# A change to a kernel

A Trainium2 kernel in raw Bass. Each change is traced through the code before it is run; then its result is given, and at the end why.

## The inputs

The reference program's inputs, by name, type and shape:

~~~text
x: float32 [32, 128, 128]
ctx_1024: float32 [32, 128, 128]
mask_BxSxS2_bf0: bool [32, 128, 128]
L0_attn_wq: float32 [1024, 128]
L0_attn_bq: float32 [1024]
L0_attn_wk: float32 [1024, 128]
L0_attn_bk: float32 [1024]
L0_attn_wv: float32 [1024, 128]
L0_attn_bv: float32 [1024]
L0_attn_wo: float32 [128, 1024]
L0_attn_bo: float32 [128]
L0_xattn_Wq: float32 [128, 128]
L0_xattn_bq: float32 [128]
L0_xattn_Wk: float32 [128, 128]
L0_xattn_bk: float32 [128]
L0_xattn_Wv: float32 [128, 128]
L0_xattn_bv: float32 [128]
L0_xattn_Wo: float32 [128, 128]
L0_xattn_bo: float32 [128]
L0_ffn_gamma: float32 [128]
L0_ffn_beta: float32 [128]
L0_ffn_Wr: float32 [128, 8]
L0_ffn_br: float32 [8]
L0_ffn_W1: float32 [8, 128, 512]
L0_ffn_b1: float32 [8, 512]
L0_ffn_W2: float32 [8, 512, 128]
L0_ffn_b2: float32 [8, 128]
L1_xattn_wq: float32 [128, 128]
L1_xattn_bq: float32 [128]
L1_xattn_wk: float32 [128, 128]
L1_xattn_bk: float32 [128]
L1_xattn_wv: float32 [128, 128]
L1_xattn_bv: float32 [128]
L1_xattn_wo: float32 [128, 128]
L1_xattn_bo: float32 [128]
L1_ffn_Wg: float32 [128, 16]
L1_ffn_bg: float32 [16]
L1_ffn_W1: float32 [16, 128, 512]
L1_ffn_b1: float32 [16, 512]
L1_ffn_W2: float32 [16, 512, 128]
L1_ffn_b2: float32 [16, 128]
~~~

## The kernel

This version passes the check below. Parts that the changes do not touch are left out, as marked.

~~~python
import concourse.bass as bass
from concourse import mybir
from contextlib import ExitStack
F32 = mybir.dt.float32
F16 = mybir.dt.float16
BF16 = mybir.dt.bfloat16
U32 = mybir.dt.uint32
I32 = mybir.dt.int32
U8 = mybir.dt.uint8
ALU = mybir.AluOpType
ACT = mybir.ActivationFunctionType
AX = mybir.AxisListType
P = 128
B = 32
S = 128
D = 128
H = 16
QUAD = 4
NQUAD = B // QUAD
UNITS = 4
HU = H // UNITS
LN_EPS = 1e-5
E0, E1 = 8, 16
F = 512
CAP1 = S * B // E1
WIDE = 256
# ... lines 27 to 35 left out
def attention_pass(nc, tag, src, dst, w, k, ctx_src=None, mask_src=None, scale=1.0):
    own = ctx_src is None
    masked = own or mask_src is not None
    DH = 64 if own else 8
    DV = DH + 1
    NC = 8 if own else 4
    NP = 20 if own else 9
    NQK = 2 * NC
    NST = 3
    sems = []
    with ExitStack() as ctx:
        def sb(name, shape, dt):
            return ctx.enter_context(nc.sbuf_tensor(f"{tag}_{name}", shape, dt))
        def sem(name):
            sems.append(nc.alloc_semaphore(f"{tag}_{name}"))
            return sems[-1]
        held = {e: sem(f"held_{e}") for e in ("sp", "pool", "dve")}
# ... lines 53 to 63 left out
        WN = {"q": NC * P, "k": NC * P, "v": H * DH, "o": (H * DH // P) * D}
# ... lines 65 to 67 left out
        wh = {n: sb(f"w{n}h", [P, WN[n]], F16) for n in names}
        wl = {n: sb(f"w{n}l", [P, WN[n]], F16) for n in names}
        stage = [sb(f"stage{i}", [P, max(WN.values())], F32) for i in range(NST)]
        bias = sb("bias", [P, 4 if own else 2, NC], F32)
# ... lines 72 to 89 left out
        else:
            cin = [sb(f"cin{i}", [P, QUAD, D], F32) for i in range(2)]
            ch, cl = sb("ch", [P, QUAD * S], F16), sb("cl", [P, QUAD * S], F16)
            high = [sb(f"high{i}", [P, QUAD * S], F16) for i in range(2)]
# ... lines 94 to 116 left out
        prj = [ps("proj0"), ps("proj1")]
        avp = ps("attended")
        msc = ps("misc")
        s_const, s_wh, s_wl = sem("const"), sem("w_high"), sem("w_low")
        s_stage = [sem(f"stage{i}") for i in range(NST)]
# ... lines 122 to 196 left out
        count = lambda events: sum(e[0] in MISC for e in events)
# ... lines 198 to 218 left out
        def low_weights(eng, ops, unit, g):
            eng.wait_ge(s_exp, unit + 1)
            wait(eng, s_av, unit - 3)
            ops.tensor_tensor(pl[g][:], pf[g % 2][:], ph[g][:], ALU.subtract).then_inc(s_plow, 1)
# ... lines 223 to 231 left out
        def _(sp):
# ... lines 233 to 239 left out
            def load_weights(n):
                name = names[n]
                if n >= NST:
                    sp.wait_ge(s_wl, n - NST + 1)
                sp.dma_start(stage[n % NST][:, 0:WN[name]], w[name]).then_inc(s_stage[n % NST], 16)
            load_weights(0)
            for to, frm in consts:
                sp.dma_start(to, frm).then_inc(s_const, 16)
# ... lines 248 to 303 left out
        def _(pe):
# ... lines 305 to 318 left out
            def handle(what, n, par, b, g, m):
# ... lines 320 to 332 left out
                elif what == "piece":
# ... lines 334 to 338 left out
                    if own and g < NQK:
                        c = slice((g // 2) * P, (g // 2 + 1) * P)
                        for t, name in enumerate((("q", "qs"), ("k", "ks"))[g % 2]):
                            wait(pe, s_proj_free, 2 * f + (t - 1))
                            three(prj[t][:], wh[name][:, c], wl[name][:, c], xh[:], xl[:], True, True).then_inc(s_proj, 1)
# ... lines 344 to 360 left out
                elif what == "scores":
                    if g == 0 and bb == 0:
                        if own:
                            pe.wait_ge(s_qklo, NQK * (n + 2))
                        else:
                            pe.wait_ge(s_proj_free, NP * (n + 1) + NQK)
                            pe.wait_ge(s_kblock, 16 * HU * (n + 2))
# ... lines 368 to 451 left out
                elif what == "out":
                    for c in range(no):
                        mm = three(msc[:, 0:D], attTh[:, c, :], attTl[:, c, :], wh["o"][:, c * D:(c + 1) * D],
                                   wl["o"][:, c * D:(c + 1) * D], c == 0, c == no - 1)
# ... lines 456 to 458 left out
        def _(act):
            for n, name in enumerate(names):
                act.wait_ge(s_stage[n % NST], 16 * (n // NST + 1))
                nc.scalar.copy(wh[name][:], stage[n % NST][:, 0:WN[name]]).then_inc(s_wh, 1)
            act.wait_ge(s_ready, 1)
            def handle(what, n, par, b, g, m):
# ... lines 465 to 467 left out
                if what in ("xT", "ctxT"):
                    act.wait_ge(s_misc, m + 1)
                    nc.scalar.copy((xh if what == "xT" else ch)[:], msc[:]).then_inc(s_misc_hi, 1)
                elif what == "maxT":
                    act.wait_ge(s_misc, m + 1)
                    nc.scalar.copy(maxT[bb % 2][:], msc[:, 0:P // 2].bitcast(BF16))\
# ... lines 474 to 476 left out
                elif what == "piece":
                    f = NP * (n + 1) + g
                    kk = NQK * (n + 1) + g
                    if own and 1 <= g <= NQK:
                        act.wait_ge(s_full, kk)
                        p = g - 1
                        nc.scalar.copy(qkh[1 - par][p % 2][:, p // 2, :], full[p % 2][:]).then_inc(s_qkhi, 1)
                    if own and g >= NQK:
                        for t in range(2):
                            act.wait_ge(s_proj, 2 * f + (t + 1))
                            last = nc.scalar.copy(vh[1 - par][:, g - NQK, 8 * t:8 * t + 8, 0:DH],
                                                  prj[t][:].rearrange("p (h d) -> p h d", d=DH))
                            last.then_inc(s_proj_hi, 1)
                    if not own:
                        act.wait_ge(s_proj, f + 1)
                        if g < NQK:
                            wait(act, s_proj_free, f - 1)
                            nc.scalar.activation(high[g % 2][:], prj[g % 2][:], ACT.Identity,
                                                 bias=low_bias[:, g % 2, g // 2:g // 2 + 1],
                                                 scale=low_rows[:, g % 2:g % 2 + 1]).then_inc(s_proj_hi, 1)
                        else:
                            nc.scalar.copy(vh[1 - par][:, :, :, 0:DH],
                                           prj[0][:].rearrange("p (b h d) -> p b h d", b=QUAD, d=DH))\
# ... lines 500 to 506 left out
                elif what == "attT":
# ... lines 508 to 510 left out
                    nc.scalar.copy(attTh[:, c:c + n_, :], msc[:, 0:n_ * P].rearrange("p (c t) -> p c t", c=n_))\
# ... lines 512 to 518 left out
        def _(pool):
# ... lines 520 to 522 left out
            for i in range(2):
                nc.gpsimd.memset(vh[i][:, :, :, DH:DV], 1.0)
                nc.gpsimd.memset(vl[i][:, :, :, DH:DV], 0.0).then_inc(s_link, 1)
# ... lines 526 to 532 left out
            def split(row, bb):
# ... lines 534 to 537 left out
                x = negmax[bb % 2][:].rearrange("p (u j) -> p u j", u=UNITS)
                part = [max3[bb % 2][:, :, HU * t:HU * t + HU] for t in range(NSPLIT)]
                nc.gpsimd.tensor_copy(part[0], x).then_inc(s_link, 1)
                pool.wait_ge(s_link, at + 1)
                nc.gpsimd.tensor_tensor(part[1], x, part[0], ALU.subtract).then_inc(s_split, 1)
            def handle(what, n, par, b, g, m):
                row = 4 * n + b
                if what == "piece" and own:
                    f = NP * (n + 1) + g
                    kk = NQK * (n + 1) + g
                    if 2 <= g < NQK + 2:
                        p = g - 2
                        pool.wait_ge(s_qkhi, kk - 1)
                        nc.gpsimd.tensor_tensor(qkl[1 - par][p % 2][:, p // 2, :], full[p % 2][:],
                                                qkh[1 - par][p % 2][:, p // 2, :], ALU.subtract)\
# ... lines 553 to 559 left out
                if what == "piece" and g == NP - 3:
# ... lines 561 to 572 left out
                if what == "low" and not masked:
# ... lines 574 to 583 left out
        def _(dve):
            nconst = 7 + (3 if own else 1)
            dve.wait_ge(s_const, 16 * nconst)
# ... lines 587 to 591 left out
            no = H * DH // P
# ... lines 593 to 595 left out
            if not own:
                for t in range(2):
                    link(nc.vector.tensor_scalar(low_bias[:, t, :], bias[:, t, :], low_rows[:, t:t + 1], None,
                                                 ALU.mult))
            for n, name in enumerate(names):
                dve.wait_ge(s_wh, n + 1)
                nc.vector.tensor_tensor(wl[name][:], stage[n % NST][:, 0:WN[name]], wh[name][:],
                                        ALU.subtract).then_inc(s_wl, 1)
# ... lines 604 to 606 left out
            dve.wait_ge(s_wl, len(names))
            dve.sem_inc(s_ready, 1)
            def handle(what, n, par, b, g, m, hi):
                if what == "low" and masked:
# ... lines 611 to 614 left out
                if what in ("xT", "ctxT"):
                    dve.wait_ge(s_misc_hi, hi + 1)
                    h, l = (xh, xl) if what == "xT" else (ch, cl)
                    nc.vector.tensor_tensor(l[:], msc[:], h[:], ALU.subtract).then_inc(s_misc_free, 1)
                elif what == "piece":
                    f = NP * (n + 1) + g
                    kk = NQK * (n + 1) + g
                    if own and g < NQK:
                        wait(dve, s_full, kk - 1)
                        for t, table in enumerate((cos, sin)):
                            dve.wait_ge(s_proj, 2 * f + (t + 1))
                            nc.vector.scalar_tensor_tensor(
                                out=rot[g % 2][t][:], in0=prj[t][:], scalar=bias[:, 2 * (g % 2) + t, g // 2:g // 2 + 1],
                                in1=table[:], op0=ALU.add, op1=ALU.mult).then_inc(s_proj_free, 1)
                    elif own:
                        for t in range(2):
                            dve.wait_ge(s_proj_hi, 8 * (n + 1) + (2 * (g - NQK) + t + 1))
                            nc.vector.tensor_tensor(vl[1 - par][:, g - NQK, 8 * t:8 * t + 8, 0:DH],
                                                          prj[t][:].rearrange("p (h d) -> p h d", d=DH),
                                                          vh[1 - par][:, g - NQK, 8 * t:8 * t + 8, 0:DH],
                                                    ALU.subtract).then_inc(s_proj_free, 1)
                    elif g < NQK:
                        dve.wait_ge(s_proj_hi, f + 1)
                        if g == 1:
                            wait(dve, s_kblock, 16 * HU * (n + 1))
                        ins = nc.vector.scalar_tensor_tensor(
                            out=krows[:, g // 2].rearrange("p b t -> p (b t)") if g % 2 else qk[1 - par][:, g // 2, :],
                            in0=prj[g % 2][:], scalar=bias[:, g % 2, g // 2:g // 2 + 1], in1=high[g % 2][:],
                            op0=ALU.add, op1=ALU.subtract).then_inc(s_proj_free, 1)
                    else:
                        dve.wait_ge(s_proj_hi, f + 1)
                        nc.vector.tensor_tensor(vl[1 - par][:, :, :, 0:DH],
                                                prj[0][:].rearrange("p (b h d) -> p b h d", b=QUAD, d=DH),
                                                vh[1 - par][:, :, :, 0:DH], ALU.subtract).then_inc(s_proj_free, 1)
                elif what == "scores":
# ... lines 650 to 652 left out
                    nc.vector.tensor_reduce(negmax[bb % 2][:, HU * seat(g):HU * seat(g) + HU],
                                            scp[g % 2][:].rearrange("p (h t) -> p h t", h=HU),
                                            AX.X, ALU.max, negate=True).then_inc(s_max, 1)
                elif what == "attend":
                    if own or g == 3:
                        dve.wait_ge(s_av, unit + 1)
                        v = avp[:, 0:NA * DV].rearrange("p (h d) -> p h d", d=DV)
                        nc.vector.reciprocal(recip[:], v[:, :, DH]).then_inc(s_rec, 1)
                        dve.wait_ge(s_rec, (unit if own else row) + 1)
                        i = g % 2 if own else bb % 2
                        nc.vector.tensor_tensor(att[i][:], v[:, :, 0:DH],
                                                recip[:].unsqueeze(2).to_broadcast([P, NA, DH]), ALU.mult)\
                            .then_inc(s_norm, 1)
                elif what == "attT":
# ... lines 667 to 669 left out
                    nc.vector.tensor_tensor(attTl[:, c:c + n_, :], msc[:, 0:n_ * P].rearrange("p (c t) -> p c t", c=n_),
                                            attTh[:, c:c + n_, :], ALU.subtract).then_inc(s_misc_free, 1)
# ... lines 672 to 681 left out
                elif what == "norm":
# ... lines 683 to 686 left out
                    nc.vector.tensor_scalar(xout[q][:, bb, :], ysum[:], mv[:, 0:1], rstd[:], ALU.subtract,
# ... lines 688 to 701 left out
                    H_OPEN + H_FIRST + H_STEP * (NQUAD - 2))
            walk_hi()
    release_semaphores(nc, sems)
def cross_attention_pass(nc, tag, src, ctx_src, dst, w, k, scale, mask_src=None):
    masked = mask_src is not None
    DH, DV = 8, 9
# ... lines 708 to 714 stand in the diff
        def sb(name, shape, dt):
            return ctx.enter_context(nc.sbuf_tensor(f"{tag}_{name}", shape, dt))
        def many(count, name, shape, dt):
            return [sb(f"{name}{i}", shape, dt) for i in range(count)]
        def ps(name, width=512):
            return ctx.enter_context(nc.psum_tensor(f"{tag}_{name}", [P, width], F32))
        def sem(name):
            sems.append(nc.alloc_semaphore(f"{tag}_{name}"))
            return sems[-1]
        ident, ident4 = sb("ident", [P, P], F32), sb("ident4", [P, QUAD * P], BF16)
        sel = sb("sel", [P, HU, P], BF16)
        bias, vbias, expo = sb("bias", [P, 2], F32), sb("vbias", [P, 1], F32), sb("expo", [P, QUAD], F32)
        vbias_b, obias, obias4 = sb("vbias_b", [P, P], F32), sb("obias", [P, D], F32), sb("obias4", [P, QUAD, D], F32)
        names = ("q", "k", "v", "o")
        stage = {n: sb(f"stage_{n}", [P, P], F32) for n in names}
        wh = {n: sb(f"w{n}h", [P, P], F16) for n in names}
        wl = {n: sb(f"w{n}l", [P, P], F16) for n in names}
# ... lines 732 to 738 stand in the diff
        max2, maxT = many(2, "max2", [P, UNITS, 32], BF16), many(2, "maxT", [P, P], BF16)
        pf = many(3, "pf", [P, HU * P], F32)
        ph, pl = many(4, "ph", [P, HU * P], F16), many(4, "pl", [P, HU * P], F16)
        recip, att = sb("recip", [P, H], F32), many(2, "att", [P, H, DH], F32)
        attTh, attTl = sb("attTh", [P, P], F16), sb("attTl", [P, P], F16)
        stats, mv = sb("stats", [P, 6], F32), many(2, "mv", [P, QUAD, 2], F32)
        veps, rstd = many(2, "veps", [P, QUAD], F32), many(2, "rstd", [P, QUAD], F32)
        if masked:
            rawmask, addmask = many(2, "rawmask", [P, QUAD, P], U8), many(2, "addmask", [P, QUAD, P], BF16)
        scp = ps("scores", 1024)
        stp = [ps(f"scoresT{i}") for i in range(3)]
        prj, avp, msc = ps("proj"), ps("attended"), ps("misc")
        s_const, s_wh, s_wl, s_vb, s_obp, s_ob = (sem(n) for n in ("const", "w_high", "w_low", "vbias_b", "obias_ps",
                                                                   "obias4"))
        s_w = {n: sem(f"w_{n}") for n in names}
        s_more = sem("more_const")
        s_zero, s_ones = sem("qk_zeroed"), sem("v_ones")
        s_xin, s_cin, s_min, s_qk, s_out = ([sem(f"{n}{i}") for i in range(2)] for n in ("x_in", "ctx_in", "mask_in",
                                                                                             "qk_laid", "x_out"))
        s_prj, s_hi, s_lo = sem("proj_ps"), sem("proj_high"), sem("proj_low")
        s_S, s_max, s_half, s_split = sem("scores_ps"), sem("max"), sem("max_high"), sem("max_split")
        s_mT, s_mTs, s_T, s_exp, s_pl = sem("maxT_ps"), sem("maxT"), sem("scoresT_ps"), sem("exp"), sem("p_low")
        s_av, s_rec, s_att, s_aT, s_ah, s_al = (sem(n) for n in ("attended_ps", "reciprocal", "att", "attT_ps", "attT_high",
                                                                 "attT_low"))
# ... lines 763 to 765 left out
        FIRST, LAST = -25, NU + 18
        steps = range(FIRST, LAST + 1)
# ... lines 768 to 770 left out
        def late(eng, sem_, value):
            if value > 0:
                eng.wait_ge(sem_, value)
        def prep(s):
            return [(p, i) for p, lag in ((XT, -25), (Q, -22), (CT, -19), (K, -16), (V, -13))
# ... lines 776 to 778 left out
        def _(sp):
# ... lines 780 to 782 left out
                sp.dma_start(xin[q % 2][:], src[QUAD * q:QUAD * q + QUAD].rearrange("b t d -> t b d")).then_inc(s_xin[q % 2], 16)
            def load_ctx(q):
                late(sp, s_prj, NPRJ * (q - 2) + CT + 1)
                sp.dma_start(cin[q % 2][:], ctx_src[QUAD * q:QUAD * q + QUAD].rearrange("b t d -> t b d"))\
                  .then_inc(s_cin[q % 2], 16)
            def load_mask(q):
# ... lines 789 to 801 stand in the diff
            sp.dma_start(ident4[:], k["ident4"]).then_inc(s_const, 16)
            for n in names[0:2]:
                sp.dma_start(stage[n][:], w[n]).then_inc(s_w[n], 16)
            load_ctx(0)
            for n in names[2:4]:
                sp.dma_start(stage[n][:], w[n]).then_inc(s_w[n], 16)
            for to, frm in ((sel[:], k["sel"]), (vbias[:], w["vbias"]), (expo[:], k["expo4"]),
                            (obias[:], w["obias"].partition_broadcast(P))):
# ... lines 810 to 823 stand in the diff
                    load_ctx(q)
                    if masked:
                        load_mask(q)
                q = at(s, 34, 16, NQUAD)
                if q is not None:
                    sp.wait_ge(s_ln, q + 1)
# ... lines 830 to 834 left out
        def _(pe):
# ... lines 836 to 844 left out
            def project(p, q):
                late(pe, s_lo, NPRJ * q + p)
                if p == XT or p == CT:
                    pe.wait_ge((s_xin if p == XT else s_cin)[q % 2], 16 * (q // 2 + 1))
                    t = (xin if p == XT else cin)[q % 2]
                    for b in range(QUAD):
                        mm = nc.tensor.transpose(prj[:, b * P:(b + 1) * P], t[:, b, :], ident[:])
                elif p == V:
                    for b in range(QUAD):
                        c = slice(b * S, (b + 1) * S)
                        mm = three(prj[:, c], ch[:, c], cl[:, c], wh["v"][:], wl["v"][:], True, True)
                else:
                    n, a, l = ("q", xh, xl) if p == Q else ("k", ch, cl)
                    mm = three(prj[:], wh[n][:], wl[n][:], a[:], l[:], True, True)
                mm.then_inc(s_prj, 1)
            def scores(pair):
                r, a = divmod(pair, 2)
                q, b = divmod(r, QUAD)
                if a == 0 and b == 0:
                    pe.wait_ge(s_qk[q % 2], 16 * NREL * (q // 2 + 1))
# ... lines 865 to 868 left out
                if masked:
                    for t in range(2):
                        nc.tensor.matmul(scp[:, 512 * t:512 * t + 512], ident4[:, 0:P],
                                         addmask[q % 2][:, b, :].unsqueeze(1).to_broadcast([P, HU, P]),
                                         start=True, stop=False, skip_group_check=True)
                for g in range(HU):
                    for t in range(2):
                        rows = slice(32 * (2 * a + t), 32 * (2 * a + t) + 32)
                        mm = nc.tensor.matmul(scp[:, 512 * t + P * g:512 * t + P * g + P], qt[q % 2][rows, g, cols],
                                              kt[q % 2][rows, g, cols], start=not masked and g == 0, stop=True,
                                              skip_group_check=True)
                mm.then_inc(s_S, 1)
            def turned_scores(u):
                r, j = divmod(u, UNITS)
# ... lines 883 to 888 left out
                rows = slice(32 * j, 32 * j + 32)
                return [(stp[u % 3][:, g * P:(g + 1) * P], kt[q % 2][rows, g, cols], qt[q % 2][rows, g, cols],
                         not masked and g == 0) for g in range(HU)]
            def subtract_max(u):
                r, j = divmod(u, UNITS)
                if j == 0:
                    pe.wait_ge(s_mTs, r + 1)
                rows = slice(32 * j, 32 * j + 32)
                return [(stp[u % 3][:, g * P:(g + 1) * P], sel[rows, g, :], maxT[r % 2][rows, :]) for g in range(HU)]
            pe.wait_ge(s_const, 48)
            for s in steps:
                if s == -22:
# ... lines 901 to 911 stand in the diff
                u1, u2 = at(s, -1, 1, NU), at(s, -2, 1, NU)
                subtract = subtract_max(u1) if u1 is not None else [None] * HU
                product = turned_scores(u2) if u2 is not None else [None] * HU
                for minus, prod in zip(subtract, product):
                    if prod:
                        out, lhs, rhs, first = prod
# ... lines 918 to 924 left out
                if u is not None:
                    r, j = divmod(u, UNITS)
                    q, b = divmod(r, QUAD)
                    if j == 0:
                        late(pe, s_att, r)
                        if b == 0:
                            pe.wait_ge(s_lo, NPRJ * (q + 1))
                    pe.wait_ge(s_pl, u + 1)
                    for g in range(HU):
                        h = HU * j + g
# ... lines 935 to 938 left out
                r = at(s, -3, UNITS, B)
# ... lines 940 to 944 left out
                r = at(s, 7, UNITS, B)
# ... lines 946 to 953 left out
                for p, q in prep(s):
                    project(p, q)
                r = at(s, 10, UNITS, B)
                if r is not None:
                    pe.wait_ge(s_al, r + 1)
                    take_misc((s_y, r + 1))
# ... lines 960 to 970 stand in the diff
                    late(act, s_T, UNITS * (r - 1))
                    nc.scalar.copy(maxT[r % 2][:], msc[:, 0:P // 2].bitcast(BF16)).then_inc(s_mTs, 1)
                r = at(s, 8, UNITS, B)
                if r is not None:
                    act.wait_ge(s_aT, r + 1)
                    nc.scalar.copy(attTh[:], msc[:, 0:P]).then_inc(s_ah, 1)
# ... lines 977 to 983 left out
                for p, q in prep(s - 1):
                    act.wait_ge(s_prj, NPRJ * q + p + 1)
                    if p == XT or p == CT:
                        nc.scalar.copy((xh if p == XT else ch)[:], prj[:]).then_inc(s_hi, 1)
                    elif p == V:
                        late(act, s_av, 4 * UNITS * (q - 1))
                        nc.scalar.copy(vh[q % 2][:, :, :, 0:DH], prj[:].rearrange("p (b h d) -> p b h d", b=QUAD, d=DH))\
                            .then_inc(s_hi, 1)
# ... lines 992 to 1004 stand in the diff
                nc.gpsimd.memset(max2[i][:], 0.0).then_inc(s_ones, 1)
            pool.wait_ge(s_ones, 6)
            pool.wait_ge(s_more, 16 * 4)
            for s in steps:
                u = at(s, 1, 1, NU)
                if u is not None:
                    pool.wait_ge(s_exp, u + 1)
                    late(pool, s_av, u - 3)
                    nc.gpsimd.tensor_tensor(pl[u % 4][:], pf[u % 3][:], ph[u % 4][:], ALU.subtract).then_inc(s_pl, 1)
                r = at(s, -4, UNITS, B)
                if r is not None:
                    pool.wait_ge(s_max, 2 * r + 2)
                    late(pool, s_mT, r - 1)
                    high, low = (max2[r % 2][:, :, HU * part:HU * part + HU] for part in range(2))
                    nc.gpsimd.tensor_copy(high, negmax[r % 2][:]).then_inc(s_half, 1)
                    pool.wait_ge(s_half, r + 1)
                    nc.gpsimd.tensor_tensor(low, negmax[r % 2][:], high, ALU.subtract).then_inc(s_split, 1)
                q = at(s, -12, 16, NQUAD)
                if q is not None and masked:
                    pool.wait_ge(s_min[q % 2], 16 * (q // 2 + 1))
                    late(pool, s_T, 4 * UNITS * (q - 1))
# ... lines 1026 to 1034 left out
                q = at(s, 26, 16, NQUAD)
                if q is not None:
                    pool.wait_ge(s_mv, QUAD * (q + 1))
                    late(pool, s_ln, q - 1)
                    nc.gpsimd.tensor_scalar(veps[q % 2][:], mv[q % 2][:, :, 1], LN_EPS, None, ALU.add).then_inc(s_ve, 1)
                    pool.wait_ge(s_ve, q + 1)
# ... lines 1041 to 1055 stand in the diff
                    v = avp[:, 0:H * DV].rearrange("p (h d) -> p h d", d=DV)
                    nc.vector.reciprocal(recip[:], v[:, :, DH]).then_inc(s_rec, 1)
                    dve.wait_ge(s_rec, r + 1)
                    late(dve, s_aT, r - 1)
                    nc.vector.tensor_tensor(att[r % 2][:], v[:, :, 0:DH], recip[:].unsqueeze(2).to_broadcast([P, H, DH]),
                                            ALU.mult).then_inc(s_att, 1)
# ... lines 1062 to 1070 left out
                r = at(s, 8, UNITS, B)
                if r is not None:
                    dve.wait_ge(s_ah, r + 1)
                    nc.vector.tensor_tensor(attTl[:], msc[:, 0:P], attTh[:], ALU.subtract).then_inc(s_al, 1)
                r = at(s, 11, UNITS, B)
# ... lines 1076 to 1081 left out
                r = at(s, 12, UNITS, B)
# ... lines 1083 to 1087 left out
                y = at(s, 13, UNITS, B)
# ... lines 1089 to 1092 left out
                for b in range(QUAD):
                    q = at(s, 27 + 2 * b, 16, NQUAD)
                    if q is not None:
# ... lines 1096 to 1098 left out
                        ins = nc.vector.tensor_scalar(xout[q % 2][:, b, :], ysum[q % 2][:, b, :], mv[q % 2][:, b, 0:1],
                                                      rstd[q % 2][:, b:b + 1], ALU.subtract, ALU.mult)
                        if b == QUAD - 1:
                            ins.then_inc(s_ln, 1)
                for p, q in prep(s - 2):
                    dve.wait_ge(s_hi, NPRJ * q + p + 1)
                    if p == XT or p == CT:
                        high, low = (xh, xl) if p == XT else (ch, cl)
                        nc.vector.tensor_tensor(low[:], prj[:], high[:], ALU.subtract).then_inc(s_lo, 1)
                    elif p == V:
                        late(dve, s_av, 4 * UNITS * (q - 1))
                        nc.vector.tensor_tensor(vl[q % 2][:, :, :, 0:DH],
                                                prj[:].rearrange("p (b h d) -> p b h d", b=QUAD, d=DH),
# ... lines 1112 to 1120 stand in the diff
                        ins = nc.vector.tensor_tensor(obias4[:, b, :], obias[:], msc[:, 0:D], ALU.add)
                    ins.then_inc(s_ob, 1)
    release_semaphores(nc, sems)
def mixture_pass(nc, tag, src, dst, w, k, slots, results, experts, top, tiles, width, normed=False, cap=None):
    E, NF, NT, W = experts, F // P, tiles, width
    NW = W // P
    planned = cap is None
    NI = S * B // W
    NS = 2 * E
    NX = 4
    NST = 6
    sems = []
    with ExitStack() as ctx:
        def sb(name, shape, dt):
            return ctx.enter_context(nc.sbuf_tensor(f"{tag}_{name}", shape, dt))
        def sem(name):
            sems.append(nc.alloc_semaphore(f"{tag}_{name}"))
            return sems[-1]
        def two(name, shape, dt=F32):
            return [sb(f"{name}{i}", shape, dt) for i in range(2)]
        def ps(name):
            return ctx.enter_context(nc.psum_tensor(f"{tag}_{name}", [P, 512], F32))
        held = {e: sem(f"held_{e}") for e in ("sp", "pool", "dve")}
# ... lines 1144 to 1148 left out
        rows = sb("rows", [P, B, D], F32) if normed else x
# ... lines 1150 to 1160 left out
        one, seen, before = (sb(n, [P, E, B], F32) for n in ("one", "seen", "before"))
        count, start = sb("count", [P, E], F32), sb("start", [P, E], F32)
# ... lines 1163 to 1165 left out
        if planned:
            steps, tile_no = sb("steps", [P, 1, NI], F32), sb("tile_no", [P, NT], F32)
# ... lines 1168 to 1170 left out
        w1h, w1l = sb("w1h", [P, E * F], F16), sb("w1l", [P, E * F], F16)
        w2h, w2l = sb("w2h", [P, E * F], F16), sb("w2l", [P, E * F], F16)
        b1, b1h, b1l = sb("b1", [P, E * F // P], F32), sb("b1h", [P, E * F // P], F16), sb("b1l", [P, E * F // P], F16)
        b1p = sb("b1p", [P, E * F], F16)
        ones_w = sb("ones_w", [P, W], F16)
        const = sb("const", [P, E * D], F32)
        stage = [sb(f"stage{i}", [P, F], F32) for i in range(NST)]
        if normed:
            b1c, b1ch, b1cl = (sb(n, [P, E * NF], t) for n, t in (("b1c", F32), ("b1ch", F16), ("b1cl", F16)))
# ... lines 1180 to 1182 left out
        xh, xl = two("xh", [P, W], F16), two("xl", [P, W], F16)
        hh, hl = two("hh", [P, NF * W], F16), two("hl", [P, NF * W], F16)
# ... lines 1185 to 1192 left out
        s_const, s_k, s_ready = sem("const"), sem("dve_step"), sem("ready")
# ... lines 1194 to 1196 left out
        s_hot, s_rank, s_slot, s_blank, s_zero, s_sent = (sem("hot"), sem("ranks_ps"), sem("slots"), sem("blank"),
                                                         sem("zeroed"), sem("rows_sent"))
        s_stage, s_wh, s_wl, s_b1h, s_b1l, s_b1p, s_fill, s_c = (
            [sem(f"stage{i}") for i in range(NST)], sem("w_high"), sem("w_low"), sem("b1_high"), sem("b1_low"), sem("b1_rows"), sem("filled"),
# ... lines 1201 to 1208 left out
        def piece(n):
# ... lines 1210 to 1212 left out
        def late(eng, s, j, back, inc=1):
            if not (isinstance(j, int) and j < back):
                eng.wait_ge(s, inc * (j - (back - 1)))
# ... lines 1216 to 1223 left out
        if planned:
            consts += [(steps[:, 0, :], k["steps"]), (tile_no[:], k["tile_no"])]
        NC = 16 * len(consts)
        ZR = 8 * P
        @block.sync
        def _(sp):
# ... lines 1230 to 1232 left out
            for to, frm in consts:
                sp.dma_start(to, frm).then_inc(s_const, 16)
# ... lines 1235 to 1237 left out
            for r in range(0, NT * W, ZR):
                sp.dma_start(slots[r:r + ZR, :].rearrange("(a p) d -> p a d", p=P),
                             blank[:].to_broadcast([P, 8, D])).then_inc(s_zero, 16)
            for n in range(NS):
                late(sp, s_wl, n, NST)
                sp.dma_start(stage[n % NST][:], piece(n)[0]).then_inc(s_stage[n % NST], 16)
# ... lines 1244 to 1248 left out
            def load(j, i):
                late(sp, s_turn, j, NX)
                sp.dma_start(xg[i][:], slots[bass.ds(j * W, W), :].rearrange("(a p) d -> p a d", p=P))\
                  .then_inc(s_in[i], 16)
            def store(j, i):
                hold(sp, s_y, j + 1, held["sp"])
                sp.dma_start(results[bass.ds(j * W, W), :].rearrange("(a p) d -> p a d", p=P), yo[i][:])\
# ... lines 1256 to 1274 left out
        def _(pe):
            pe.wait_ge(s_const, NC)
            def turn_rows(n):
# ... lines 1278 to 1282 left out
                for b in range(QUAD):
                    mm = nc.tensor.transpose(pX[n % 2][:, b * P:(b + 1) * P], rows[:, 4 * n + b, :], ident[:])
# ... lines 1285 to 1323 left out
            def up(j, i, e):
                pe.wait_ge(s_xl, j + 1)
                late(pe, s_hl, j, 2)
                for c in range(NF):
                    at = c * W
                    o = pH[i][at // 512][:, at % 512:at % 512 + W]
                    v = bass.ds(e * F + c * P, P)
# ... lines 1331 to 1335 left out
            def down(j, i, e):
                pe.wait_ge(s_hl, j + 1)
                late(pe, s_y, j, 2)
                for a in range(NW):
                    o = pY[i][:, a * D:(a + 1) * D]
                    for c in range(NF):
                        r = slice(c * W + a * P, c * W + a * P + P)
                        v = bass.ds((e * NF + c) * D, D)
# ... lines 1344 to 1347 left out
            def experts_of(j, n):
                if not planned:
                    return [j + t for t in range(n)]
                return nc.values_load_multi_w_load_instructions(tile_expert[0:1, bass.ds(j, n)],
# ... lines 1352 to 1377 left out
        def _(act):
            for n in range(NQUAD):
                act.wait_ge(s_T, n + 1)
                late(act, s_logit, n, 2)
                nc.scalar.copy(xT[n % 2][:], pX[n % 2][:]).then_inc(s_Tsb, 1)
            act.wait_ge(s_less, 1)
            nc.scalar.activation(prob[:], prob[:], ACT.Exp).then_inc(s_exp, 1)
            nc.scalar.copy(b1h[:], b1[:]).then_inc(s_b1h, 1)
            if normed:
                nc.scalar.activation(b1ch[:], b1c[:], ACT.Relu).then_inc(s_b1h, 1)
            for n in range(NS):
                act.wait_ge(s_stage[n % NST], 16 * (n // NST) + 16)
                nc.scalar.copy(piece(n)[1], stage[n % NST][:]).then_inc(s_wh, 1)
            def tile(j, i):
                act.wait_ge(s_turn, j + 1)
                late(act, s_H, j, 2)
                nc.scalar.copy(xh[i][:], pT[:, 0:W]).then_inc(s_xh, 1)
# ... lines 1395 to 1412 left out
        def _(pool):
# ... lines 1414 to 1416 left out
            pool.wait_ge(s_const, NC)
# ... lines 1418 to 1435 left out
            pool.wait_ge(s_zero, 16 * (NT * W // ZR))
# ... lines 1437 to 1461 left out
        def _(dve):
# ... lines 1463 to 1471 left out
            dve.wait_ge(s_const, NC)
# ... lines 1473 to 1500 left out
            nc.vector.tensor_tensor(prob[:], prob[:], be(peak[:].unsqueeze(2)), ALU.subtract).then_inc(s_less, 1)
# ... lines 1502 to 1566 left out
            nc.vector.tensor_tensor(b1l[:], b1[:], b1h[:], ALU.subtract).then_inc(s_b1l, 1)
# ... lines 1568 to 1570 left out
            for n in range(NS):
                dve.wait_ge(s_wh, n + 1)
                nc.vector.tensor_tensor(piece(n)[2], stage[n % NST][:], piece(n)[1], ALU.subtract).then_inc(s_wl, 1)
            dve.wait_ge(s_wl, NS)
# ... lines 1575 to 1592 left out
            def tile(j, i):
                dve.wait_ge(s_xh, j + 1)
                nc.vector.tensor_tensor(xl[i][:], pT[:, 0:W], xh[i][:], ALU.subtract).then_inc(s_xl, 1)
# ... lines 1596 to 1639 left out
            def combine(n):
# ... lines 1641 to 1643 left out
                for t in range(top):
                    for b in range(QUAD):
                        sofar = x[:, 4 * n + b, :] if t == 0 else got[i][:, b, 0, :]
                        to = got[i][:, b, 0, :] if t < top - 1 or normed else x[:, 4 * n + b, :]
# ... lines 1648 to 1674 left out
def position_attention_pass(nc, tag, src, dst, k):
    scale = float(D) ** -0.5
    TG = 4
    NG = S // (4 * TG)
    sems = []
    with ExitStack() as ctx:
        def sb(name, shape, dt):
            return ctx.enter_context(nc.sbuf_tensor(f"{tag}_{name}", shape, dt))
        def sem(name):
            sems.append(nc.alloc_semaphore(f"{tag}_{name}"))
            return sems[-1]
# ... lines 1686 to 1691 left out
        top, bias, total, recip = (two(n, [P, TG]) for n in ("top", "bias", "total", "recip"))
# ... lines 1693 to 1696 left out
        s_c, s_T, s_Ts, s_S, s_b, s_e, s_P, s_Ps, s_Y, s_y, s_mv, s_r, s_o, s_st, s_k = (
            sem(n) for n in ("const", "turned", "turned_sb", "scores", "bias", "exp", "p_turned", "p_turned_sb",
# ... lines 1699 to 1701 left out
        def late(eng, s, n, back):
            if n >= back:
                eng.wait_ge(s, n - back + 1)
# ... lines 1705 to 1710 left out
        def _(sp):
            for to, frm in ((ident[:], k["ident"]), (identb[:], k["ident4"][:, 0:P]), (blocks[:], k["blocks"]),
                            (expo[:], k["expo4"])):
                sp.dma_start(to, frm).then_inc(s_c, 16)
# ... lines 1715 to 1725 left out
        def _(pe):
# ... lines 1727 to 1756 left out
        def _(act):
            def turned(n, i):
                act.wait_ge(s_T, n + 1)
                late(act, s_S, n, 2)
                nc.scalar.copy(xT[i][:], xTp[i][:]).then_inc(s_Ts, 1)
# ... lines 1762 to 1770 left out
            def p_turned(n, i):
                act.wait_ge(s_P, n + 1)
                late(act, s_Y, n, 2)
                nc.scalar.copy(pT[i][:], pTp[i][:]).then_inc(s_Ps, 1)
            skewed([(0, turned), (1, exp), (2, p_turned)])
        @block.gpsimd
        def _(pool):
# ... lines 1778 to 1786 left out
        def _(dve):
            steps = [0]
            def link(ins):
                steps[0] += 1
                ins.then_inc(s_k, 1)
                dve.wait_ge(s_k, steps[0])
            def peak(n, i):
# ... lines 1794 to 1796 left out
                nc.vector.tensor_scalar(bias[i][:], top[i][:], -scale, None, ALU.mult).then_inc(s_b, 1)
# ... lines 1798 to 1821 left out
def decoder_kernel(nc, out, **a):
# ... lines 1823 to 1825 left out
    def rows(name, shape=(B, S, D)):
        return nc.dram_tensor(name, shape, F32, kind="Internal").ap()
# ... lines 1828 to 1838 left out
def constants():
# ... lines 1840 to 1864 left out
    c["steps"] = np.tile(np.arange(S * B // WIDE, dtype=np.float32) * WIDE, (P, 1))
    c["tile_no"] = np.tile(np.arange(TILES0, dtype=np.float32), (P, 1))
    at = np.arange(P) // B
# ... lines 1868 to 1887 left out
def attention_layout(own, wq, bq, wk, bk, wv, bv, wo, bo):
    import numpy as np
    rows = rows_own if own else rows_cross
# ... lines 1891 to 1938 left out
~~~

## The check

Each version is built for the chip and then run in the instruction-level simulator with its race detector on. The run must end, and the outputs must be finite and agree with the reference within bounds. A version can fail by a data race, a semaphore race, a deadlock, NaN or inf, wrong values, a read of memory that it has not written, or a refusal by the build. The simulator fills memory that was never written with NaN and refuses most reads of bytes that still belong to an earlier tile.

## Change 1, to the kernel above

~~~diff
--- before.py
+++ after.py
@@ -708,7 +708,7 @@
     WIDTH = QUAD * S
     NU = UNITS * B
     NPRJ = 5
-    NREL = 24
+    NREL = 8
     XT, Q, CT, K, V = range(NPRJ)
     sems = []
     with ExitStack() as ctx:
@@ -732,7 +732,7 @@
         xin, cin = many(2, "xin", [P, QUAD, D], F32), many(2, "cin", [P, QUAD, D], F32)
         xres, ysum, xout = (many(2, n, [P, QUAD, D], F32) for n in ("xres", "ysum", "xout"))
         xh, xl, ch, cl = (sb(n, [P, WIDTH], F16) for n in ("xh", "xl", "ch", "cl"))
-        qnh, qnl, knh, knl = (sb(n, [P, WIDTH], F16) for n in ("qnh", "qnl", "knh", "knl"))
+        qn, kn = sb("qn", [P, 3, WIDTH], F16), sb("kn", [P, 3, WIDTH], F16)
         qt, kt = many(2, "qt", [P, HU, WIDTH], F16), many(2, "kt", [P, HU, WIDTH], F16)
         vh, vl = many(2, "vh", [P, QUAD, H, DV], F16), many(2, "vl", [P, QUAD, H, DV], F16)
         negmax = many(2, "negmax", [P, UNITS, HU], F32)
@@ -789,13 +789,19 @@
                 late(sp, s_mask, q - 1)
                 sp.dma_start(rawmask[q % 2][:], mask_src[QUAD * q:QUAD * q + QUAD].rearrange("b t d -> t b d"))\
                   .then_inc(s_min[q % 2], 16)
-            def lay(q, piece, to, parts):
+            def lay(q, piece, to, frm):
                 sp.wait_ge(s_lo, NPRJ * q + piece + 1)
+                if q < 2:
+                    sp.wait_ge(s_zero, 2 * q + 2)
                 late(sp, s_T, 4 * UNITS * (q - 1))
-                for r, frm in enumerate(parts):
-                    for j in range(UNITS):
-                        sp.dma_start(to[q % 2][32 * j + DH * r:32 * j + DH * r + DH].rearrange("d g t -> d (g t)"),
-                                     frm[32 * j:32 * j + 32]).then_inc(s_qk[q % 2], 16)
+                t = to[q % 2]
+                for j in range(UNITS):
+                    rows, out = frm[32 * j:32 * j + 32], t[32 * j:32 * j + 3 * DH]
+                    step, deep = 3 * WIDTH, HU * WIDTH
+                    sp.dma_start(bass.AP(tensor=out.tensor, offset=out.offset,
+                                         ap=[[DH * deep, 3], [WIDTH, 32], [1, WIDTH]]),
+                                 bass.AP(tensor=rows.tensor, offset=rows.offset,
+                                         ap=[[WIDTH, 3], [step, 32], [1, WIDTH]])).then_inc(s_qk[q % 2], 16)
             load_x(0)
             sp.dma_start(ident[:], k["ident"]).then_inc(s_const, 16)
             sp.dma_start(bias[:], w["bias"]).then_inc(s_const, 16)
@@ -810,14 +816,13 @@
                 sp.dma_start(to, frm).then_inc(s_more, 16)
             if masked:
                 load_mask(0)
-            sp.wait_ge(s_zero, 4)
             for s in steps:
                 q = at(s, -18, 16, NQUAD)
                 if q is not None:
-                    lay(q, Q, qt, (qnh, qnh, qnl))
+                    lay(q, Q, qt, qn)
                 q = at(s, -14, 16, NQUAD)
                 if q is not None:
-                    lay(q, K, kt, (knh, knl, knh))
+                    lay(q, K, kt, kn)
                 q = at(s, -34, 16, NQUAD)
                 if q:
                     load_x(q)
@@ -901,11 +906,11 @@
                     pe.wait_ge(s_wl, 1)
                 elif s == -16:
                     pe.wait_ge(s_wl, 2)
-                    pe.wait_ge(s_more, 16 * 4)
                 elif s == -13:
                     pe.wait_ge(s_wl, 3)
                 elif s == -12:
                     pe.wait_ge(s_wl, 4)
+                    pe.wait_ge(s_more, 16 * 4)
                     pe.wait_ge(s_vb, 1)
                     take_misc((s_ob, 1))
                     nc.tensor.matmul(msc[:, 0:D], vbias_b[:], stage["o"][:], start=True, stop=True).then_inc(s_obp, 1)
@@ -960,11 +965,12 @@
                     three(msc[:, 0:D], attTh[:], attTl[:], wh["o"][:], wl["o"][:], True, True).then_inc(s_o, 1)
         @block.scalar
         def _(act):
-            for n in names:
-                act.wait_ge(s_w[n], 16)
-                nc.scalar.copy(wh[n][:], stage[n][:]).then_inc(s_wh, 1)
             act.wait_ge(s_const, 48)
             for s in steps:
+                for n, at_step in zip(names, (FIRST, FIRST + 1, FIRST + 4, FIRST + 5)):
+                    if s == at_step:
+                        act.wait_ge(s_w[n], 16)
+                        nc.scalar.copy(wh[n][:], stage[n][:]).then_inc(s_wh, 1)
                 r = at(s, -2, UNITS, B)
                 if r is not None:
                     act.wait_ge(s_mT, r + 1)
@@ -992,13 +998,13 @@
                     else:
                         late(act, s_qk[1 - q % 2], 16 * NREL * ((q + 1) // 2))
                         c = 0 if p == Q else 1
-                        nc.scalar.activation((qnh if p == Q else knh)[:], prj[:], ACT.Identity, bias=bias[:, c:c + 1])\
+                        nc.scalar.activation((qn if p == Q else kn)[:, 0, :], prj[:], ACT.Identity, bias=bias[:, c:c + 1])\
                             .then_inc(s_hi, 1)
         @block.gpsimd
         def _(pool):
             for i in range(2):
-                nc.gpsimd.memset(qt[i][:].rearrange("p g t -> p (g t)"), 0.0).then_inc(s_zero, 1)
-                nc.gpsimd.memset(kt[i][:].rearrange("p g t -> p (g t)"), 0.0).then_inc(s_zero, 1)
+                nc.gpsimd.memset(qt[i][:].rearrange("p g t -> p (g t)").bitcast(F32), 0.0).then_inc(s_zero, 1)
+                nc.gpsimd.memset(kt[i][:].rearrange("p g t -> p (g t)").bitcast(F32), 0.0).then_inc(s_zero, 1)
             for i in range(2):
                 nc.gpsimd.memset(vh[i][:, :, :, DH:DV], 1.0).then_inc(s_ones, 1)
                 nc.gpsimd.memset(vl[i][:, :, :, DH:DV], 0.0).then_inc(s_ones, 1)
@@ -1041,15 +1047,15 @@
                     nc.gpsimd.tensor_tensor(rstd[q % 2][:], veps[q % 2][:], expo[:], ALU.pow).then_inc(s_r, 1)
         @block.vector
         def _(dve):
-            for i, n in enumerate(names):
-                dve.wait_ge(s_wh, i + 1)
-                nc.vector.tensor_tensor(wl[n][:], stage[n][:], wh[n][:], ALU.subtract).then_inc(s_wl, 1)
-                if i == 1:
-                    dve.wait_ge(s_const, 48)
+            for s in steps:
+                for i, (n, at_step) in enumerate(zip(names, (FIRST, FIRST + 2, FIRST + 5, FIRST + 8))):
+                    if s == at_step:
+                        dve.wait_ge(s_wh, i + 1)
+                        nc.vector.tensor_tensor(wl[n][:], stage[n][:], wh[n][:], ALU.subtract).then_inc(s_wl, 1)
+                if s == -13:
                     dve.wait_ge(s_more, 16 * 4)
                     nc.vector.tensor_copy(vbias_b[:], vbias[:].to_broadcast([P, P])).then_inc(s_vb, 1)
-            dve.wait_ge(s_ones, 6)
-            for s in steps:
+                    dve.wait_ge(s_ones, 6)
                 r = at(s, 6, UNITS, B)
                 if r is not None:
                     dve.wait_ge(s_av, UNITS * (r + 1))
@@ -1112,9 +1118,11 @@
                                                 vh[q % 2][:, :, :, 0:DH], ALU.subtract).then_inc(s_lo, 1)
                     else:
                         late(dve, s_qk[1 - q % 2], 16 * NREL * ((q + 1) // 2))
-                        high, low, c = (qnh, qnl, 0) if p == Q else (knh, knl, 1)
-                        nc.vector.scalar_tensor_tensor(out=low[:], in0=prj[:], scalar=bias[:, c:c + 1], in1=high[:],
-                                                       op0=ALU.add, op1=ALU.subtract).then_inc(s_lo, 1)
+                        parts, low, c = (qn, 2, 0) if p == Q else (kn, 1, 1)
+                        nc.vector.tensor_copy(parts[:, 3 - low, :], parts[:, 0, :])
+                        nc.vector.scalar_tensor_tensor(out=parts[:, low, :], in0=prj[:], scalar=bias[:, c:c + 1],
+                                                       in1=parts[:, 0, :], op0=ALU.add, op1=ALU.subtract)\
+                            .then_inc(s_lo, 1)
                 if s == -11:
                     dve.wait_ge(s_obp, 1)
                     for b in range(QUAD):
~~~

### Trace

1. Hunks in order:
 - `NREL` 24 to 8 (increments per quad on `s_qk`).
 - `qnh, qnl, knh, knl` become `qn`, `kn` of [P, 3, 512] F16.
 - `lay` issues 4 DMAs built from hand-made `bass.AP` patterns, and waits on `s_zero` only for q < 2.
 - The single `sp.wait_ge(s_zero, 4)` is removed. The `lay` calls pass `qn` and `kn`.
 - PE's wait on `s_more` moves from step -16 to -12.
 - ACT's `wh` copies move into the step loop, at -25, -24, -21, -20.
 - ACT writes slot 0 of `qn`/`kn`.
 - Pool memsets `qt`/`kt` through an F32 bitcast.
 - DVE's `wl` work moves to -25, -23, -20, -17. `vbias_b` and the `s_ones` wait move to -13. DVE's `s_const` wait is gone.
 - DVE adds a `tensor_copy` of slot 0 before the low part.

2. Does the count match `NREL`? `lay` has `for j in range(UNITS)`, which is 4 DMAs for Q and 4 for K, so 8 per quad and 128 on `s_qk[q % 2]`. PE waits `16 * NREL * (q // 2 + 1)`: q=0 and q=1 give 128, q=7 gives 512. The quads of parity 1 are 1, 3, 5, 7, so 4*128 = 512. Each wait needs the full total of everything issued so far, so no partial filling can meet it. The next same-parity quad's DMAs stand behind `late(sp, s_T, 4 * UNITS * (q - 1))`, unchanged.

3. Are the three slots in the old order? Q: `parts, low, c = (qn, 2, 0)`, and the copy goes to slot 3-2 = 1, giving high, high, low. That equals `(qnh, qnh, qnl)`. K: low = 1, and the copy goes to slot 2, giving high, low, high. That equals `(knh, knl, knh)`.

4. The new `tensor_copy` has no increment of its own. Its source, slot 0, is written by ACT and covered by `dve.wait_ge(s_hi, ...)`. The next DVE instruction reads slot 0 and PSUM, not the copied slot, so no same-engine read-after-write arises. SP reads the copied slot after `s_lo`, raised by that next instruction. The Trainium skill gives VectorE as strict FIFO, and the passing `obias4` loop signals only on its last instruction. Overwrite: for q=1 both ACT and DVE wait `s_qk[0]` >= 128, which covers both lays of quad 0; for q=2 `s_qk[1]` >= 128; for q=7 `s_qk[0]` >= 512, quads 0, 2, 4, 6. The old reads of all three slots are finished.

5. Do the hand-made patterns name the intended elements? A row of `qt` is HU*WIDTH = 2048 elements (`deep`), and a row of `qn` is 1536 (`step`). Destination flat index: (32j + 8r)*2048 + 512i + x, with r<3, i<32. i=0 is partition 32j+8r, g=0; i=5 is the next partition, g=1; i=31 is partition +7, g=3. Source: (32j + i)*1536 + 512r + x, which is partition 32j+i, slot r. The old code put row 4d+g of part r into partition 8r+d, column block g, so with i = 4d+g the two agree. For j=3 the last destination is partition 119, element 2047, and the last source is partition 127, element 1535. Both lie inside their tensors.

6. Is the pattern legal for a DMA? Destination dim 1 crosses rows by flat arithmetic: i=4 is 2048 elements, one whole row. Source dim 0 steps 512 inside a row and dim 1 steps the partition. The Trainium skill's DMA rules say such an SBUF pattern builds and runs but mis-addresses on silicon, because the partition comes from dim 0 alone, and that only the plain transposed form is refused by neuron-cc. So on a chip the result is not to be trusted. Under this check the question is whether the simulator takes the pattern flat or as the chip does, and whether the source counts as that refused transposed form. The printed lines do not settle either. Under the flat reading step 5 gives the right values; this remains the main exposure.

7. Zeroing. Pool issues qt0, kt0, qt1, kt1, each adding 1. `sp.wait_ge(s_zero, 2 * q + 2)` gives 2 for q=0, covering qt0 and kt0, and 4 for q=1, covering all. Later quads reuse buffers already ordered. PE reads the zero rows 32j+24 to 32j+31 after `s_qk`, whose DMAs were issued after SP's wait, so the chain reaches the memset. The bitcast makes 2048 F16 into 1024 F32 over the same 4096 bytes, and zero has the same bytes.

8. DVE lost `dve.wait_ge(s_const, 48)`, yet reads `bias` at the first Q (step -20). ACT still has `act.wait_ge(s_const, 48)` before its loop, and DVE waits `s_hi`, raised after that. The order holds transitively. PE's `sel` is first read by `subtract_max` at step -1 and `s_more` is waited at -12. DVE's `vbias` and `obias` reads follow `s_more` at -13.

9. Can the moved weight work deadlock? DVE at -25 needs `s_wh` 1 (ACT -25); at -23 needs 2 (ACT -24); at -20 needs 3 (ACT -21); at -17 needs 4 (ACT -20). PE needs `s_wl` 1 at -22, 2 at -16, 3 at -13, 4 at -12, produced at -25, -23, -20, -17. ACT's projections lag PE by one step and DVE's by two, so every producer stands at an earlier step or needs nothing later. PE at -12 needs `s_vb`, raised by DVE at -13 after `s_more` only. The wait `s_ones` 6 depends only on Pool's opening memsets. SP's first `lay`, at -18, needs `s_lo` 2, from DVE at -20; all weight and constant loads are issued before the loop.

10. The `s_ones` wait at -13 precedes DVE's V work at -11 and its `s_lo` increment, and PE's attended step waits `NPRJ * (q + 1)` on `s_lo`, so the ones column is ordered. ACT's `vh` writes at -12 cover 0:DH, disjoint from the memset column DH:DV.

11. Space: `qn` and `kn` take 6144 bytes against 4096 before, 2 KiB more per partition, in a pass whose large printed buffers come to roughly 80 KiB. The new copy has one F16 SBUF input and an SBUF output, legal on VectorE; the ACT write into slot 0 is likewise an ordinary SBUF output.

12. Weighing: synchronisation, counts, slot contents and startup order close. The riskiest access is the hand-made SBUF pattern in `lay`. It is closed in flat indexing by `ap=[[DH * deep, 3], [WIDTH, 32], [1, WIDTH]]` against `[[WIDTH, 3], [step, 32], [1, WIDTH]]`, and is doubtful under the chip's partition rule. If the version fails, a refusal of that pattern or misplaced data would come first. The forecast is a pass in the simulator, held with moderate confidence.

Verdict before the run: it passes the check (chance of passing: 66 in 100).

### Result

The version was refused by the build.

~~~text
ValueError: I-13878: neuron-cc cannot compile the DMA traced at kernel.py:801. Its source access pattern on cross0_qn is [[512, 3], [1536, 32], [1, 512]] ([step, count] in elements, after Bass reshaped it to match the other side), starting at element 0. Dim 0 has a step of 512, but dim 0 on SB visits partitions, which are 1536 elements apart in this tensor. To stay inside one partition, make that partition dim 0 with a count of 1 and put the steps in later dims, for example tile[p : p + 1, :].rearrange("o (a b) -> o a b", b=...). To visit several partitions, step a multiple of 1536 elements, or issue one DMA for each step of dim 0.
  line 1945, in kernel: r = run_bass_kernel_spmd(nc, [{f"in_{n}": v for n, v in arrays.items()}], core_ids=[0])
~~~

## Trying a fix

Step 6 named this pattern and left open whether the build would refuse it. The message answers for `cross0_qn`: `[WIDTH, 3]` heads the source, so dim 0 steps 512 where partitions lie 1536 apart. One repair puts whole partitions in dim 0 on both sides. Spacing destination rows four apart allows this with few DMAs.

~~~diff
--- before.py
+++ after.py
@@ -709,5 +709,5 @@
     NU = UNITS * B
     NPRJ = 5
-    NREL = 8
+    NREL = 6
     XT, Q, CT, K, V = range(NPRJ)
     sems = []
@@ -795,12 +795,9 @@
                     sp.wait_ge(s_zero, 2 * q + 2)
                 late(sp, s_T, 4 * UNITS * (q - 1))
-                t = to[q % 2]
-                for j in range(UNITS):
-                    rows, out = frm[32 * j:32 * j + 32], t[32 * j:32 * j + 3 * DH]
-                    step, deep = 3 * WIDTH, HU * WIDTH
-                    sp.dma_start(bass.AP(tensor=out.tensor, offset=out.offset,
-                                         ap=[[DH * deep, 3], [WIDTH, 32], [1, WIDTH]]),
-                                 bass.AP(tensor=rows.tensor, offset=rows.offset,
-                                         ap=[[WIDTH, 3], [step, 32], [1, WIDTH]])).then_inc(s_qk[q % 2], 16)
+                deep = HU * WIDTH
+                for r in range(3):
+                    out = to[q % 2][r:P]
+                    sp.dma_start(bass.AP(tensor=out.tensor, offset=out.offset, ap=[[4 * deep, P // 4], [1, deep]]),
+                                 frm[:, r, :]).then_inc(s_qk[q % 2], 16)
             load_x(0)
             sp.dma_start(ident[:], k["ident"]).then_inc(s_const, 16)
~~~

Source dim 0 steps 1536 over 128 partitions; destination dim 0 steps 8192, four rows of 2048. Part r, source row 4D+g goes to row 4D+r, block g, in both `qt` and `kt`, so each 32-row product keeps its terms; rows 4D+3 stay zero. Three DMAs per piece make `NREL` 6. Risks are the reshaping of 128 by 512 against 32 by 2048, a race detector that widens interleaved rows, and left-out readers of the row order. Chance of passing: 74 in 100.

The patched version passed the check.

The run confirms that the build takes these patterns, that `qt` and `kt` in the new row order give right values, and that `NREL = 6` matches the three DMAs per piece; the patched version was not run on a chip. The patch cures the fault. It gives up one DMA carrying all three parts of a 32-row group: each DMA now carries one part for all groups, and rows 4D+3 stay zero.

## Why change 1 failed

The message gives the rule for the refusal: dim 0 of this SBUF pattern visits partitions and must step whole rows of the tensor, here 1536 elements, while the source steps 512. The Trainium skill's page on DMA bandwidth and descriptors gives the other half: the partition comes from dim 0 alone, and later dims move only along that partition. The source's dim 1, which steps 1536, breaks that half. So does the destination's `[WIDTH, 32]`, which runs past the 2048-element row; the patch removes both. Before the change each part was read from a `[P, WIDTH]` tile and `lay` issued one DMA per part and group, so the slot index never entered an SBUF pattern.

On a chip. The build refuses this version, so no program exists and nothing reaches a chip.

The trace in hindsight. The forecast of the trace was wrong. Step 6 held the fault and let it go: it quoted the rule that the partition comes from dim 0 alone and the refusal of the plain transposed form, then left open whether this source was that form. The row length and both steps already stood in step 5. The check includes a build for the chip, so no simulator reading could rescue the version.

Step 5 verified the element mapping only under flat indexing. Step 12 called the access closed in flat indexing and doubtful under the chip's partition rule, yet still forecast a pass.

Step 9's lags are right: `prep(s - 1)` puts ACT one step behind PE and `prep(s - 2)` puts DVE two behind PE. Step 7's zero rows, 32j+24 to 32j+31, are right for the version it traced; the patched version has its zero rows elsewhere.

To carry over. When a change builds an SBUF access pattern for a DMA by hand, divide dim 0's step by the tensor's row length. If dim 0 has a count above 1 and its step is not a whole number of rows, or if a later dim steps whole rows or runs past the row's end, matching flat indices do not make the pattern sound.
